# A change to a kernel

A Trainium2 kernel in raw Bass. Each change is traced through the code before it is run; then its result is given, and at the end why.

## The inputs

The reference program's inputs, by name, type and shape:

~~~text
x: float32 [32, 32, 256]
itok_B_0_7: int32 [32]
fside_8xS_0: float32 [8, 32]
itok_B_1_198: int32 [32]
L0_cond_weights: float32 [8, 32, 32]
L0_attn_Wq: float32 [256, 256]
L0_attn_Wkv: float32 [256, 128]
L0_attn_Wo: float32 [256, 256]
L0_attn_bo: float32 [256]
L0_cond2_weights: float32 [200, 32, 32]
L0_ffn_w_gate: float32 [1024, 256]
L0_ffn_w_up: float32 [1024, 256]
L0_ffn_w_down: float32 [256, 1024]
~~~

## The kernel

This version passes the check below. Parts that the changes do not touch are left out, as marked.

~~~python
from contextlib import ExitStack
import numpy as np
import concourse.bass as bass
from concourse import mybir
F32 = mybir.dt.float32
F32R = mybir.dt.float32r
I32 = mybir.dt.int32
BF16 = mybir.dt.bfloat16
ALU = mybir.AluOpType
ACT = mybir.ActivationFunctionType
AX_X = mybir.AxisListType.X
P = 128
B, T, C = 32, 32, 256
H, KVH = 16, 4
HD = C // H
REP = H // KVH
NSUBJ, NCOND = 8, 200
HID = 1024
GB = P // T
NG = B // GB
CG = 2
NCH = NG // CG
CB = CG * GB
CT = CG * P
KT = C // P
RH = REP // 2
MT = HID // P
GD = KVH * HD
KROWS = GD + T + 2 * KVH
GRING = 6
PLAIN = 2
NARROW = (NCH - 2) * MT
WT = 2 * CT
WRING = GRING // 2
WLAST = MT - 1
MASKED = -1.0e38
SUBJ, COND, OWN, HEAD, BATCH = 0, B, 2 * B, 2 * B + 1, 2 * B + 1 + KVH
NUMBER, NSEL, SAME = BATCH + GB, BATCH + GB + 1, BATCH + GB + 3
NHEAD = SAME + T
def tables():
    p = np.arange(P)
    head = (((p // HD) % KVH)[:, None] == np.arange(KVH)).astype(np.float32)
    batch = ((p // T)[:, None] == np.arange(GB)).astype(np.float32)
    number = p[:, None].astype(np.float32)
    nsel = (p[:, None] // T + GB * np.arange(2)).astype(np.float32)
    same = ((p % T)[:, None] == np.arange(T)).astype(np.float32)
    return np.ascontiguousarray(np.concatenate([head, batch, number, nsel, same], axis=1))
def score_rows():
    start = 2.0 ** (-2.0 ** (-(np.log2(H) - 3.0)))
    slopes = np.array([start ** (i + 1) for i in range(H)], np.float32).reshape(REP, KVH)
    s, g = np.arange(T), np.arange(KVH)
    k_mask = np.broadcast_to((s[:, None] == s)[:, None, :], (T, KVH, T))
    k_slope = (g[:, None] == g)[:, :, None] * s.astype(np.float32)
    k_one = np.broadcast_to((g[:, None] == g)[:, :, None], (KVH, KVH, T))
    k = np.concatenate([x.astype(np.float32).reshape(-1, KVH * T) for x in (k_mask, k_slope, k_one)])
    r = np.arange(REP)
    r = (r % RH) * 2 + r // RH
    q_mask = np.broadcast_to(np.where(s[:, None] > s, np.float32(MASKED), np.float32(0))[:, None, :], (T, REP, T))
    q_slope = np.broadcast_to(slopes[r].T[:, :, None], (KVH, REP, T))
    q_t = -slopes[r].T[:, :, None] * s.astype(np.float32)
    q = np.concatenate([x.astype(np.float32).reshape(-1, REP * T) for x in (q_mask, q_slope, q_t)])
    return np.ascontiguousarray(np.tile(np.stack([k, q], axis=1), (1, 1, CB)))
def adaln_attn_ffn(nc, x, header, side, rows, w_cond, w_cond2, w_qkv, w_o, b_o, w_ffn, out):
    ctx = ExitStack()
    with ctx:
        def sb(name, shape, dt=F32):
            return ctx.enter_context(nc.sbuf_tensor(name, shape, dt))
        def bank(name):
            return ctx.enter_context(nc.psum_tensor(name, [P, 512], F32))
        def sem(name):
            return ctx.enter_context(nc.semaphore(name))
        head = sb("head", [P, NHEAD], I32)
        subj = head[:, SUBJ:SUBJ + B]
        tab = head[:].bitcast(F32)
        head_mask = tab[:, HEAD:HEAD + KVH]
        batch_mask = tab[:, BATCH:BATCH + GB]
        number_of_p = tab[:, NUMBER:NUMBER + 1]
        same_c = tab[:, SAME:SAME + T]
        wtab = sb("wtab", [P, 2, T])
        side_sb = sb("side_sb", [NSUBJ, T])
        onehot = sb("onehot", [NSUBJ, CB])
        side_of = sb("side_of", [NSUBJ, CB, T])
        ones = sb("ones", [NSUBJ, P])
        bias_bc = sb("bias_bc", [P, B * T])
        own_side = sb("own_side", [B, T])
        side_rows_all = nc.dram_tensor("side_rows_all", (1, B * T), F32, kind="Internal").ap()
        w1bd = sb("w1bd", [P, NG, GB, T])
# ... lines 88 to 104 left out
        vbd = sb("vbd", [P, 2, CB, KVH, HD])
# ... lines 106 to 109 left out
        pT = sb("pT", [P, 2, CB, P])
        attn = sb("attn", [P, RH, CB, T])
        z_hi = sb("z_hi", [P, KT, NCH * CT], F32R)
        z_lo = sb("z_lo", [P, KT, NCH * CT], F32R)
        th = sb("th", [P, 2, WT])
        silu2 = sb("silu2", [P, 2, WT])
        gated = sb("gated", [P, GRING, CT])
        selected = gated[:, 0:2, :].rearrange("p k (b c) -> p k b c", b=CB)
        g_hi = sb("g_hi", [P, GRING, CT], F32R)
        g_lo = sb("g_lo", [P, GRING, CT], F32R)
        wide = [t[:].rearrange("p (w n) t -> p w (n t)", n=2) for t in (gated, g_hi, g_lo)]
        warm = sb("warm", [P, 512], BF16)
        bank_yz = bank("bank_yz")
        bank_qo = bank("bank_qo")
        bank_kv = bank("bank_kv")
        bank_sp0 = bank("bank_sp0")
        bank_sp1 = bank("bank_sp1")
        bank_gu = [bank("bank_gu0"), bank("bank_gu1")]
        bank_dn = bank("bank_dn")
        ld_head, ld_wtab, ld_side, ld_rows = sem("ld_head"), sem("ld_wtab"), sem("ld_side"), sem("ld_rows")
        got_own, laid_side, ld_bias = sem("got_own"), sem("laid_side"), sem("ld_bias")
        ld_x = [sem(f"ld_x{c}") for c in range(NCH)]
        ld_wqkv = sem("ld_wqkv")
        ld_wo, ld_bo = sem("ld_wo"), sem("ld_bo")
        ld_wf = [sem(f"ld_wf{m}") for m in range(MT)]
        got_w1 = [sem(f"got_w1_{c}") for c in range(NCH)]
        got_w2 = [sem(f"got_w2_{c}") for c in range(NCH)]
        stored = sem("stored")
        pe_sel, pe_bias, pe_y, pe_q, pe_kv = sem("pe_sel"), sem("pe_bias"), sem("pe_y"), sem("pe_q"), sem("pe_kv")
        pe_s, pe_pv = sem("pe_s"), sem("pe_pv")
        pe_wo, pe_z, pe_gu, pe_dn = sem("pe_wo"), sem("pe_z"), sem("pe_gu"), sem("pe_dn")
        pe_gate, pe_up = sem("pe_gate"), sem("pe_up")
        warm_ready, sel_ready, onehot_ready, side_ready = (
            sem("warm_ready"), sem("sel_ready"), sem("onehot_ready"), sem("side_ready"))
        ones_ready = sem("ones_ready")
        w1_ready, y_ready, bd_zeroed = sem("w1_ready"), sem("y_ready"), sem("bd_zeroed")
        kbd_ready, vt_ready = sem("kbd_ready"), sem("vt_ready")
        s_turned, max_ready = sem("s_turned"), sem("max_ready")
        sum_ready, recip_ready, pT_ready = sem("sum_ready"), sem("recip_ready"), sem("pT_ready")
        x1_ready, zlo_ready, silu_ready, gated_ready = (
            sem("x1_ready"), sem("zlo_ready"), sem("silu_ready"), sem("gated_ready"))
        out_ready = sem("out_ready")
        bias_ready = sem("bias_ready")
        q_ready, v_ready, exp_ready, attn_ready = sem("q_ready"), sem("v_ready"), sem("exp_ready"), sem("attn_ready")
        upper_ready = sem("upper_ready")
        yhi_ready, wqkv_high = sem("yhi_ready"), sem("wqkv_high")
        zhi_ready, tanh_ready, ghi_ready, whi_ready = (
            sem("zhi_ready"), sem("tanh_ready"), sem("ghi_ready"), sem("whi_ready"))
        vbd_zeroed, xb_ready, shifted, normed = sem("vbd_zeroed"), sem("xb_ready"), sem("shifted"), sem("normed")
        ylo_ready, wqkv_low, glo_ready, wlo_ready = (
            sem("ylo_ready"), sem("wqkv_low"), sem("glo_ready"), sem("wlo_ready"))
        SEL_BANK = bank_gu[1]
        FIRST_Q = [bank_qo, bank_gu[1]]
        FIRST_WO = [bank_dn, bank_gu[1]]
        FIRST_Z = [bank_yz, bank_qo]
        def score_bank(c, k):
            if c == 1:
                return (bank_sp1, bank_gu[0])[k]
            return (bank_sp0, bank_sp1)[k]
        def pv_bank(c):
            return bank_sp1 if c == 1 else bank_sp0
        LAST_GATE = [bank_gu[0], bank_qo]
        LAST_UP = [bank_gu[1], bank_kv]
        WIDE_DOWN = [bank_dn[:, 0:C], bank_dn[:, C:2 * C], bank_sp0[:, 0:C], bank_sp1[:, 0:C]]
        def halves(c):
            return 2 + c
        def after_first_q(c):
            return 2 + c
# ... lines 178 to 181 left out
        def _(sp):
            def load_x(c):
                g = slice(c * CG, (c + 1) * CG)
                sp.dma_start(x_sb[:, g, :], x_rows[:, g, :]).then_inc(ld_x[c], 16)
            def load_wf(m):
                sp.dma_start(wf[:, m, :], w_ffn[:, m, :]).then_inc(ld_wf[m], 16)
            def load_head():
                sp.dma_start(head[:], header).then_inc(ld_head, 16)
            def load_wtab():
                sp.dma_start(wtab[:], w_cond.rearrange("(k n) c d -> (n c) k d", k=2)).then_inc(ld_wtab, 16)
            def load_wqkv():
                sp.dma_start(wqkv_sb[:], w_qkv).then_inc(ld_wqkv, 16)
            def load_rows():
                sp.dma_start(kx[GD:KROWS].rearrange("p c b g s -> p c (b g s)"),
                             rows[:, 0:1, :].to_broadcast([KROWS - GD, 2, CB * P])).then_inc(ld_rows, 16)
                sp.dma_start(qx[GD:KROWS].rearrange("p c b r j t -> p c (b r j t)"),
                             rows[:, 1:2, :].to_broadcast([KROWS - GD, 2, CB * P])).then_inc(ld_rows, 16)
            def lay_side():
                sp.wait_ge(got_own, 16)
                sp.dma_start(side_rows_all.rearrange("o (b t) -> (o b) t", b=B), own_side[:]).then_inc(laid_side, 16)
            def load_bias():
                sp.wait_ge(laid_side, 16)
                sp.dma_start(bias_bc[:, CT:], side_rows_all[:, CT:].to_broadcast([P, B * T - CT])).then_inc(ld_bias, 16)
            def load_bo():
                sp.dma_start(bo_sb[:], b_o).then_inc(ld_bo, 16)
            def load_wo():
                sp.dma_start(wo_sb[:], w_o).then_inc(ld_wo, 16)
            def blocks2(c):
                sp.wait_ge(ld_head, 16)
                sp.wait_ge(bd_zeroed, 1)
                for b in range(CB):
                    grp, j = c * CG + b // GB, b % GB
                    n = sp.value_load(head[0:1, COND + c * CB + b:COND + c * CB + b + 1])
                    sp.dma_start(w2bd[j * T:(j + 1) * T, grp, j, :],
                                 w_cond2[bass.ds(n, 1)].rearrange("n c d -> (n c) d")).then_inc(got_w2[c], 16)
            def blocks1(c):
                sp.wait_ge(ld_head, 16)
                sp.wait_ge(bd_zeroed, 1)
                for b in range(CB):
                    grp, j = c * CG + b // GB, b % GB
                    n = sp.value_load(head[0:1, SUBJ + c * CB + b:SUBJ + c * CB + b + 1])
                    sp.dma_start(w1bd[j * T:(j + 1) * T, grp, j, :],
                                 w_cond[bass.ds(n, 1)].rearrange("n c d -> (n c) d")).then_inc(got_w1[c], 16)
            load_head()
            load_wtab()
            load_wqkv()
            load_rows()
            blocks1(1)
            lay_side()
            load_bias()
            load_bo()
            load_wf(1)
            load_wo()
            load_wf(2)
            load_x(2)
            load_wf(3)
            load_wf(4)
            load_wf(5)
            load_x(3)
            load_wf(6)
            load_wf(7)
            blocks2(0)
            blocks1(2)
            blocks2(1)
            blocks1(3)
            blocks2(2)
# ... lines 248 to 257 left out
        def _(pool):
# ... lines 259 to 302 left out
            def zero_values():
                pool.memset(vbd[:].rearrange("p c b g d -> p (c b g d)"), 0.0).then_inc(vbd_zeroed, 1)
            def zero_blocks():
                pool.memset(w2bd[:].rearrange("p g b d -> p (g b d)"), 0.0)
                pool.memset(w1bd[:, CG:].rearrange("p g b d -> p (g b d)"), 0.0).then_inc(bd_zeroed, 1)
            gather_side()
            zero_blocks()
            zero_values()
# ... lines 311 to 360 left out
        def _(act):
            def round_weights(m):
                act.wait_ge(ld_wf[m], 16)
                act.copy(wf_hi[:, m, :], wf[:, m, :]).then_inc(whi_ready, 1)
            def round_qkv():
                act.wait_ge(ld_wqkv, 16)
                act.copy(wqkv_hi[:], wqkv_sb[:]).then_inc(wqkv_high, 1)
            def bias_out():
                act.wait_ge(pe_bias, 1)
                act.copy(bias_bc[:, 0:CT], bank_gu[0][:, 0:CT]).then_inc(bias_ready, 1)
            def round_y(c):
                act.wait_ge(y_ready, c + 1)
                if c > PLAIN:
                    act.wait_ge(pe_q, after_first_q(c - 1))
                    act.wait_ge(pe_kv, c)
                act.copy(y_hi[:], yT[:, c % 2]).then_inc(yhi_ready, 1)
            def first_q_out(j):
                act.wait_ge(pe_q, j + 1)
                for r2 in range(2):
                    rows_in = slice(GD * r2, GD * (r2 + 1))
                    last = act.activation(qx[0:GD, 0, :, r2, j, :],
                                          FIRST_Q[j][rows_in, 0:CT].rearrange("p (b t) -> p b t", b=CB),
                                          ACT.Copy, scale=HD ** -0.5)
                if j == RH - 1:
                    last.then_inc(q_ready, 1)
# ... lines 386 to 405 left out
            def v_out(c):
                act.wait_ge(vt_ready, c + 1)
                if c == 0:
                    act.wait_ge(vbd_zeroed, 1)
                if c > 1:
                    act.wait_ge(pe_pv, c - 1)
                for g in range(KVH):
                    src = GD + T * (g // 2)
                    last = act.copy(vbd[T * g:T * (g + 1), c % 2, :, g, :], vt[src:src + T, :, g % 2, :])
                last.then_inc(v_ready, 1)
            def exp(c, k):
                act.wait_ge(shifted, c * CG + k + 1)
                v = sc[:, c % 2, k * GB:(k + 1) * GB, :]
                act.activation(v, v, ACT.Exp).then_inc(exp_ready, 1)
            def a_out(c):
                act.wait_ge(pe_pv, c + 1)
                if c > 0:
                    act.wait_ge(pe_wo, halves(c - 1))
                for k in range(1 if c == 0 else CG):
                    o = pv_bank(c)[GD * k:GD * (k + 1), :].rearrange("p (b r j t) -> p r j b t", b=GB, r=2, j=RH)
                    for r2 in range(2):
                        last = act.copy(attn[GD * r2:GD * (r2 + 1), :, k * GB:(k + 1) * GB, :], o[:, r2])
                last.then_inc(attn_ready, 1)
            def first_z_out(k):
                act.wait_ge(pe_z, k + 1)
                act.copy(z_hi[:, :, k * P:(k + 1) * P],
                         FIRST_Z[k][:, 0:KT * P].rearrange("p (f t) -> p f t", f=KT)).then_inc(zhi_ready, 1)
# ... lines 433 to 448 left out
            def last_tanh(h):
                act.wait_ge(pe_gate, WLAST + h + 1)
                act.activation(th[:, WLAST % 2, h * CT:(h + 1) * CT], LAST_GATE[h][:, 0:CT], ACT.Tanh,
                               scale=0.5).then_inc(tanh_ready, 1)
            def load_x(c):
                g = slice(c * CG, (c + 1) * CG)
                act.dma_start(x_sb[:, g, :], x_rows[:, g, :]).then_inc(ld_x[c], 16)
            def load_side():
                act.dma_start(side_sb[:], side).then_inc(ld_side, 16)
            def load_wf(m):
                act.dma_start(wf[:, m, :], w_ffn[:, m, :]).then_inc(ld_wf[m], 16)
            load_x(0)
            load_side()
            load_x(1)
            load_wf(0)
            bias_out()
            first_q_out(0)
            first_q_out(1)
            v_out(0)
# ... lines 468 to 473 left out
            v_out(1)
            round_weights(1)
            exp(1, 0)
            a_out(0)
            exp(1, 1)
            first_z_out(0)
            first_z_out(1)
# ... lines 481 to 533 left out
            last_tanh(1)
        @block.vector
        def _(dve):
            def select():
                dve.wait_ge(ld_head, 16)
                for kt in range(2):
                    last = dve.scalar_tensor_tensor(
                        out=selected[:, kt],
                        in0=subj[:, 0:CB].unsqueeze(2).to_broadcast([P, CB, T]),
                        scalar=tab[:, NSEL + kt:NSEL + kt + 1],
                        in1=same_c.unsqueeze(1).to_broadcast([P, CB, T]), op0=ALU.is_equal, op1=ALU.mult)
                last.then_inc(sel_ready, 1)
            def spread_selected():
                dve.wait_ge(pe_sel, 1)
                dve.wait_ge(ld_head, 16)
                dve.tensor_tensor(
                    w1bd[:, 0:CG],
                    SEL_BANK[:, 0:CG * T].rearrange("p (g d) -> p g d", g=CG).unsqueeze(2).to_broadcast([P, CG, GB, T]),
                    batch_mask.unsqueeze(1).unsqueeze(3).to_broadcast([P, CG, GB, T]), ALU.mult).then_inc(w1_ready, 1)
            def side_rows():
                shape = [NSUBJ, CB, T]
                dve.wait_ge(onehot_ready, 1)
                dve.wait_ge(ld_side, 16)
                dve.tensor_tensor(side_of[:], onehot[:].unsqueeze(2).to_broadcast(shape),
                                  side_sb[:].unsqueeze(1).to_broadcast(shape), ALU.mult).then_inc(side_ready, 1)
            def y_out(c):
                dve.wait_ge(pe_y, c + 1)
                if c == 0:
                    dve.wait_ge(bias_ready, 1)
                else:
                    dve.wait_ge(ld_bias, 16)
                if c >= 2:
                    dve.wait_ge(pe_q, after_first_q(c - 2))
                    dve.wait_ge(pe_kv, c - 1)
                dve.tensor_tensor(yT[:, c % 2], bank_yz[:].rearrange("p (f t) -> p f t", f=KT),
                                  bias_bc[:, c * CT:(c + 1) * CT].unsqueeze(1).to_broadcast([P, KT, CT]),
                                  ALU.add).then_inc(y_ready, 1)
# ... lines 571 to 577 left out
            def v_turn(c):
                dve.wait_ge(pe_kv, c + 1)
                if c > 0:
                    dve.wait_ge(v_ready, c)
                dve.transpose(vt[GD:P].rearrange("p b h d -> p (b h d)"), bank_kv[GD:P, 0:CT]).then_inc(vt_ready, 1)
# ... lines 583 to 599 left out
            def turn_probs(c, k):
                dve.wait_ge(normed, c * CG + k + 1)
                b = slice(k * GB, (k + 1) * GB)
                dve.transpose(pT[:, c % 2, b, :].rearrange("p b n -> p (b n)"),
                              sc[:, c % 2, b, :].rearrange("p b n -> p (b n)")).then_inc(pT_ready, 1)
            def first_a_upper():
                dve.wait_ge(pe_pv, 1)
                o = pv_bank(0)[GD:P, :].rearrange("p (b r j t) -> p r j b t", b=GB, r=2, j=RH)
                for r2 in range(2):
                    last = dve.tensor_copy(attn[GD * r2:GD * (r2 + 1), :, GB:CB, :], o[:, r2])
                last.then_inc(upper_ready, 1)
            def first_x1_out(k):
                dve.wait_ge(pe_wo, k + 1)
                dve.wait_ge(xb_ready, 1)
                dve.tensor_tensor(x1[:, k], FIRST_WO[k][:, 0:C], x1[:, k], ALU.add).then_inc(x1_ready, 1)
# ... lines 615 to 620 left out
            def first_z_low(k):
                dve.wait_ge(zhi_ready, k + 1)
                cols = slice(k * P, (k + 1) * P)
                dve.tensor_tensor(z_lo[:, :, cols], FIRST_Z[k][:, 0:KT * P].rearrange("p (f t) -> p f t", f=KT),
                                  z_hi[:, :, cols].bitcast(F32), ALU.subtract).then_inc(zlo_ready, 1)
# ... lines 626 to 672 left out
            def fill_warm():
                dve.memset(warm[:], 0.0).then_inc(warm_ready, 1)
            def fill_ones():
                dve.memset(ones[:], 1.0).then_inc(ones_ready, 1)
            def subject_onehot():
                dve.wait_ge(ld_head, 16)
                dve.tensor_scalar(onehot[:], subj[0:NSUBJ, 0:CB], number_of_p[0:NSUBJ], None,
                                  ALU.is_equal).then_inc(onehot_ready, 1)
            fill_warm()
            fill_ones()
            select()
            subject_onehot()
            side_rows()
            spread_selected()
            y_out(0)
            first_k_out()
            v_turn(0)
# ... lines 690 to 696 left out
            turn_probs(0, 0)
            row_max(1, 1)
            turn_probs(0, 1)
            first_a_upper()
            first_x1_out(0)
            first_x1_out(1)
            first_z_low(0)
# ... lines 704 to 759 left out
        def _(pe):
            def keep_warm(n):
                pe.wait_ge(warm_ready, 1)
                for _ in range(n):
                    pe.matmul(bank_kv[:], warm[:, 0:P], warm[:], start=True, stop=True)
            def sel_mm():
                pe.wait_ge(sel_ready, 1)
                pe.wait_ge(ld_wtab, 16)
                for k in range(CG):
                    for kt in range(2):
                        last = pe.matmul(SEL_BANK[:, k * T:(k + 1) * T],
                                         selected[:, kt, k * GB:(k + 1) * GB, :].rearrange("p b c -> p (b c)"),
                                         wtab[:, kt, :], start=(kt == 0), stop=(kt == 1))
                last.then_inc(pe_sel, 1)
            def bias_mm():
                pe.wait_ge(side_ready, 1)
                pe.wait_ge(ones_ready, 1)
                pe.matmul(bank_gu[0][:, 0:CT], ones[:], side_of[:].rearrange("n b d -> n (b d)"),
                          start=True, stop=True).then_inc(pe_bias, 1)
            def y_mm(c):
                pe.wait_ge(ld_x[c], 16)
                if c == 0:
                    pe.wait_ge(w1_ready, 1)
                else:
                    pe.wait_ge(got_w1[c], 16 * CB)
                if 0 < c < 3:
                    pe.wait_ge(y_ready, c)
                if c == 2:
                    pe.wait_ge(zlo_ready, 1)
                if c == 3:
                    pe.wait_ge(zlo_ready, halves(1))
                for k in range(CG):
                    for ft in range(KT):
                        last = pe.matmul(bank_yz[:, ft * CT + k * P:ft * CT + (k + 1) * P],
                                         x_sb[:, c * CG + k, ft * P:(ft + 1) * P],
                                         w1bd[:, c * CG + k].rearrange("p b d -> p (b d)"), start=True, stop=True)
                last.then_inc(pe_y, 1)
# ... lines 797 to 811 left out
            def wait_y(c):
                if c < PLAIN:
                    pe.wait_ge(y_ready, c + 1)
                    pe.wait_ge(ld_wqkv, 16)
                else:
                    pe.wait_ge(ylo_ready, c + 1 - PLAIN)
                    pe.wait_ge(wqkv_low, 1)
            def first_q_mm(j):
                wait_y(0)
                if j == 1:
                    pe.wait_ge(w1_ready, 1)
                plain_y(0, FIRST_Q[j][:, 0:CT], j * P).then_inc(pe_q, 1)
            def q_mm(c):
                wait_y(c)
# ... lines 826 to 834 left out
            def kv_mm(c):
                wait_y(c)
                if c > 0:
                    pe.wait_ge(kbd_ready, c)
                    pe.wait_ge(vt_ready, c)
                (plain_y if c < PLAIN else split_y)(c, bank_kv[:, 0:CT], C).then_inc(pe_kv, 1)
            def score_mm(c, k):
                pe.wait_ge(ld_rows, 32)
                pe.wait_ge(q_ready, c + 1)
                pe.wait_ge(kbd_ready, c + 1)
                if c == 1 and k == 0:
                    pe.wait_ge(s_turned, 2)
                if c == 1 and k == 1:
                    pe.wait_ge(bias_ready, 1)
                if c == 2 and k == 0:
                    pe.wait_ge(attn_ready, 1)
                    pe.wait_ge(upper_ready, 1)
                if c == 2 and k == 1:
                    pe.wait_ge(attn_ready, 2)
                if c == 3:
                    pe.wait_ge(attn_ready, 3)
                    pe.wait_ge(s_turned, 6)
                for b in range(GB):
                    last = pe.matmul(score_bank(c, k)[:, b * P:(b + 1) * P],
                                     kx[0:KROWS, c % 2, k * GB + b].rearrange("p g s -> p (g s)"),
                                     qx[0:KROWS, c % 2, k * GB + b].rearrange("p r j t -> p (r j t)"),
                                     start=True, stop=True)
                last.then_inc(pe_s, 1)
            def pv_mm(c):
                pe.wait_ge(pT_ready, (c + 1) * CG)
                pe.wait_ge(v_ready, c + 1)
                pe.wait_ge(s_turned, (c + 1) * CG)
                for b in range(GB):
                    for k in range(CG):
                        last = pe.matmul(pv_bank(c)[GD * k:GD * (k + 1), b * P:(b + 1) * P],
                                         vbd[:, c % 2, k * GB + b].rearrange("p g d -> p (g d)"),
                                         pT[:, c % 2, k * GB + b, :], start=True, stop=True, skip_group_check=True)
                last.then_inc(pe_pv, 1)
            def first_wo_mm(k):
                pe.wait_ge((attn_ready, upper_ready)[k], 1)
                pe.wait_ge(ld_wo, 16)
                if k == 1:
                    pe.wait_ge(q_ready, 1)
                for j in range(RH):
                    last = pe.matmul(FIRST_WO[k][:, 0:C],
                                     attn[:, j, k * GB:(k + 1) * GB, :].rearrange("p b t -> p (b t)"),
                                     wo_sb[:, j, :], start=(j == 0), stop=(j == RH - 1))
                last.then_inc(pe_wo, 1)
            def wo_mm(c):
                pe.wait_ge(attn_ready, c + 1)
                pe.wait_ge(q_ready, c + 1)
                if c == 1:
                    pe.wait_ge(zlo_ready, 2)
# ... lines 888 to 914 left out
            def up_mm(i):
# ... lines 916 to 918 left out
                if i == 0:
                    pe.wait_ge(s_turned, 4)
                if i == 1:
                    pe.wait_ge(x1_ready, 2)
                if i > 1:
                    pe.wait_ge(gated_ready, i - 1)
                for n in range(2):
# ... lines 926 to 983 left out
                                 wf[:, WLAST, 2 * C:3 * C], start=False, stop=True, skip_group_check=True)
                if k > 0:
                    last.then_inc(pe_dn, 1)
            for _ in range(12):
                keep_warm(1)
            sel_mm()
            bias_mm()
            y_mm(0)
            first_q_mm(0)
            kv_mm(0)
            first_q_mm(1)
            y_mm(1)
# ... lines 996 to 998 left out
            kv_mm(1)
            score_mm(1, 0)
            score_mm(1, 1)
            pv_mm(0)
            first_wo_mm(0)
            first_wo_mm(1)
            first_z_mm(0)
# ... lines 1006 to 1062 left out
def kernel(**inputs):
    import concourse.bacc as bacc
    from concourse.bass_utils import run_bass_kernel_spmd
    def lay(a):
        return np.ascontiguousarray(a)
    a = {k: np.asarray(v) for k, v in inputs.items()}
    x = a["x"].reshape(B * T, C)
    tab = tables().view(np.int32)
    ids = [np.broadcast_to(a[n], (P, B)).astype(np.int32) for n in ("itok_B_0_7", "itok_B_1_198")]
    ids.append(np.tile(a["itok_B_0_7"].astype(np.int32), P // B)[:, None])
    w_qkv = np.concatenate([a["L0_attn_Wq"], a["L0_attn_Wkv"]], axis=1).reshape(KT, P, C + P)
    gate_up = [a[n].reshape(MT, P, KT, P).transpose(3, 0, 2, 1).reshape(P, MT, C)
               for n in ("L0_ffn_w_gate", "L0_ffn_w_up")]
    down = a["L0_ffn_w_down"].reshape(C, MT, P).transpose(2, 1, 0)
    arrays = {
        "x": lay(x),
        "header": lay(np.concatenate(ids + [tab], axis=1)),
        "side": lay(a["fside_8xS_0"]),
        "rows": score_rows(),
        "w_cond": lay(a["L0_cond_weights"]),
        "w_cond2": lay(a["L0_cond2_weights"]),
        "w_qkv": lay(w_qkv.transpose(1, 0, 2)),
        "w_o": lay(a["L0_attn_Wo"].reshape(KT, P, C).transpose(1, 0, 2)),
# ... lines 1086 to 1089 left out
    aps = [nc.dram_tensor(f"in_{k}", v.shape, mybir.dt.from_np(v.dtype), kind="ExternalInput").ap()
           for k, v in arrays.items()]
    out = nc.dram_tensor("out_x", (B * T, C), F32, kind="ExternalOutput").ap()
# ... lines 1093 to 1096 left out
~~~

## The check

Each version is built for the chip and then run in the instruction-level simulator with its race detector on. The run must end, and the outputs must be finite and agree with the reference within bounds. A version can fail by a data race, a semaphore race, a deadlock, NaN or inf, wrong values, a read of memory that it has not written, or a refusal by the build. The simulator fills memory that was never written with NaN and refuses most reads of bytes that still belong to an earlier tile.

## Change 1, to the kernel above

~~~diff
--- before.py
+++ after.py
@@ -34,17 +34,18 @@
 WRING = GRING // 2
 WLAST = MT - 1
 MASKED = -1.0e38
-SUBJ, COND, OWN, HEAD, BATCH = 0, B, 2 * B, 2 * B + 1, 2 * B + 1 + KVH
-NUMBER, NSEL, SAME = BATCH + GB, BATCH + GB + 1, BATCH + GB + 3
-NHEAD = SAME + T
+SUBJ, COND, OWN, MINE = 0, B, 2 * B, 2 * B + 1
+SIDE = MINE + 2 * CG
+HEAD = SIDE + T
+BATCH, NUMBER, EACH = HEAD + KVH, HEAD + KVH + GB, HEAD + KVH + GB + 1
+NHEAD = EACH + NSUBJ
 def tables():
     p = np.arange(P)
     head = (((p // HD) % KVH)[:, None] == np.arange(KVH)).astype(np.float32)
     batch = ((p // T)[:, None] == np.arange(GB)).astype(np.float32)
     number = p[:, None].astype(np.float32)
-    nsel = (p[:, None] // T + GB * np.arange(2)).astype(np.float32)
-    same = ((p % T)[:, None] == np.arange(T)).astype(np.float32)
-    return np.ascontiguousarray(np.concatenate([head, batch, number, nsel, same], axis=1))
+    each = np.broadcast_to(np.arange(NSUBJ, dtype=np.float32), (P, NSUBJ))
+    return np.ascontiguousarray(np.concatenate([head, batch, number, each], axis=1))
 def score_rows():
     start = 2.0 ** (-2.0 ** (-(np.log2(H) - 3.0)))
     slopes = np.array([start ** (i + 1) for i in range(H)], np.float32).reshape(REP, KVH)
@@ -60,7 +61,7 @@
     q_t = -slopes[r].T[:, :, None] * s.astype(np.float32)
     q = np.concatenate([x.astype(np.float32).reshape(-1, REP * T) for x in (q_mask, q_slope, q_t)])
     return np.ascontiguousarray(np.tile(np.stack([k, q], axis=1), (1, 1, CB)))
-def adaln_attn_ffn(nc, x, header, side, rows, w_cond, w_cond2, w_qkv, w_o, b_o, w_ffn, out):
+def adaln_attn_ffn(nc, x, header, side, rows, w_rep, w_cond, w_cond2, w_qkv, w_o, b_o, w_ffn, out):
     ctx = ExitStack()
     with ctx:
         def sb(name, shape, dt=F32):
@@ -75,11 +76,14 @@
         head_mask = tab[:, HEAD:HEAD + KVH]
         batch_mask = tab[:, BATCH:BATCH + GB]
         number_of_p = tab[:, NUMBER:NUMBER + 1]
-        same_c = tab[:, SAME:SAME + T]
-        wtab = sb("wtab", [P, 2, T])
-        side_sb = sb("side_sb", [NSUBJ, T])
-        onehot = sb("onehot", [NSUBJ, CB])
-        side_of = sb("side_of", [NSUBJ, CB, T])
+        each_subj = tab[:, EACH:EACH + NSUBJ]
+        side_sb = tab[0:NSUBJ, SIDE:SIDE + T]
+        mine = head[:, MINE:MINE + 2 * CG]
+        wrep = sb("wrep", [P, NSUBJ, T])
+        is_mine = sb("is_mine", [P, 2 * CG, NSUBJ])
+        own_w1 = sb("own_w1", [P, CG, T])
+        onehot = sb("onehot", [NSUBJ, 2 * CB])
+        side_of = sb("side_of", [NSUBJ, 2 * CB, T])
         ones = sb("ones", [NSUBJ, P])
         bias_bc = sb("bias_bc", [P, B * T])
         own_side = sb("own_side", [B, T])
@@ -114,7 +118,7 @@
         th = sb("th", [P, 2, WT])
         silu2 = sb("silu2", [P, 2, WT])
         gated = sb("gated", [P, GRING, CT])
-        selected = gated[:, 0:2, :].rearrange("p k (b c) -> p k b c", b=CB)
+        picked = gated[:, 0:CG, :].rearrange("p g (n d) -> p g n d", n=NSUBJ)
         g_hi = sb("g_hi", [P, GRING, CT], F32R)
         g_lo = sb("g_lo", [P, GRING, CT], F32R)
         wide = [t[:].rearrange("p (w n) t -> p w (n t)", n=2) for t in (gated, g_hi, g_lo)]
@@ -126,7 +130,7 @@
         bank_sp1 = bank("bank_sp1")
         bank_gu = [bank("bank_gu0"), bank("bank_gu1")]
         bank_dn = bank("bank_dn")
-        ld_head, ld_wtab, ld_side, ld_rows = sem("ld_head"), sem("ld_wtab"), sem("ld_side"), sem("ld_rows")
+        ld_head, ld_wrep, ld_rows = sem("ld_head"), sem("ld_wrep"), sem("ld_rows")
         got_own, laid_side, ld_bias = sem("got_own"), sem("laid_side"), sem("ld_bias")
         ld_x = [sem(f"ld_x{c}") for c in range(NCH)]
         ld_wqkv = sem("ld_wqkv")
@@ -135,12 +139,12 @@
         got_w1 = [sem(f"got_w1_{c}") for c in range(NCH)]
         got_w2 = [sem(f"got_w2_{c}") for c in range(NCH)]
         stored = sem("stored")
-        pe_sel, pe_bias, pe_y, pe_q, pe_kv = sem("pe_sel"), sem("pe_bias"), sem("pe_y"), sem("pe_q"), sem("pe_kv")
+        pe_bias, pe_y, pe_q, pe_kv = sem("pe_bias"), sem("pe_y"), sem("pe_q"), sem("pe_kv")
         pe_s, pe_pv = sem("pe_s"), sem("pe_pv")
         pe_wo, pe_z, pe_gu, pe_dn = sem("pe_wo"), sem("pe_z"), sem("pe_gu"), sem("pe_dn")
         pe_gate, pe_up = sem("pe_gate"), sem("pe_up")
-        warm_ready, sel_ready, onehot_ready, side_ready = (
-            sem("warm_ready"), sem("sel_ready"), sem("onehot_ready"), sem("side_ready"))
+        warm_ready, onehot_ready, side_ready = sem("warm_ready"), sem("onehot_ready"), sem("side_ready")
+        mine_ready, picked_ready, own_ready = sem("mine_ready"), sem("picked_ready"), sem("own_ready")
         ones_ready = sem("ones_ready")
         w1_ready, y_ready, bd_zeroed = sem("w1_ready"), sem("y_ready"), sem("bd_zeroed")
         kbd_ready, vt_ready = sem("kbd_ready"), sem("vt_ready")
@@ -151,16 +155,16 @@
         out_ready = sem("out_ready")
         bias_ready = sem("bias_ready")
         q_ready, v_ready, exp_ready, attn_ready = sem("q_ready"), sem("v_ready"), sem("exp_ready"), sem("attn_ready")
-        upper_ready = sem("upper_ready")
         yhi_ready, wqkv_high = sem("yhi_ready"), sem("wqkv_high")
         zhi_ready, tanh_ready, ghi_ready, whi_ready = (
             sem("zhi_ready"), sem("tanh_ready"), sem("ghi_ready"), sem("whi_ready"))
         vbd_zeroed, xb_ready, shifted, normed = sem("vbd_zeroed"), sem("xb_ready"), sem("shifted"), sem("normed")
         ylo_ready, wqkv_low, glo_ready, wlo_ready = (
             sem("ylo_ready"), sem("wqkv_low"), sem("glo_ready"), sem("wlo_ready"))
-        SEL_BANK = bank_gu[1]
+        BIAS_BANK = [bank_gu[0], bank_dn]
         FIRST_Q = [bank_qo, bank_gu[1]]
-        FIRST_WO = [bank_dn, bank_gu[1]]
+        FIRST_PV = [bank_sp0, bank_gu[1]]
+        FIRST_WO = [bank_dn, bank_sp0]
         FIRST_Z = [bank_yz, bank_qo]
         def score_bank(c, k):
             if c == 1:
@@ -187,8 +191,6 @@
                 sp.dma_start(wf[:, m, :], w_ffn[:, m, :]).then_inc(ld_wf[m], 16)
             def load_head():
                 sp.dma_start(head[:], header).then_inc(ld_head, 16)
-            def load_wtab():
-                sp.dma_start(wtab[:], w_cond.rearrange("(k n) c d -> (n c) k d", k=2)).then_inc(ld_wtab, 16)
             def load_wqkv():
                 sp.dma_start(wqkv_sb[:], w_qkv).then_inc(ld_wqkv, 16)
             def load_rows():
@@ -201,7 +203,7 @@
                 sp.dma_start(side_rows_all.rearrange("o (b t) -> (o b) t", b=B), own_side[:]).then_inc(laid_side, 16)
             def load_bias():
                 sp.wait_ge(laid_side, 16)
-                sp.dma_start(bias_bc[:, CT:], side_rows_all[:, CT:].to_broadcast([P, B * T - CT])).then_inc(ld_bias, 16)
+                sp.dma_start(bias_bc[:, 2 * CT:], side_rows_all[:, 2 * CT:].to_broadcast([P, B * T - 2 * CT])).then_inc(ld_bias, 16)
             def load_bo():
                 sp.dma_start(bo_sb[:], b_o).then_inc(ld_bo, 16)
             def load_wo():
@@ -223,25 +225,23 @@
                     sp.dma_start(w1bd[j * T:(j + 1) * T, grp, j, :],
                                  w_cond[bass.ds(n, 1)].rearrange("n c d -> (n c) d")).then_inc(got_w1[c], 16)
             load_head()
-            load_wtab()
             load_wqkv()
             load_rows()
-            blocks1(1)
+            blocks2(0)
+            load_wo()
+            load_wf(1)
             lay_side()
             load_bias()
             load_bo()
-            load_wf(1)
-            load_wo()
             load_wf(2)
+            load_wf(3)
+            blocks1(2)
             load_x(2)
-            load_wf(3)
             load_wf(4)
             load_wf(5)
             load_x(3)
             load_wf(6)
             load_wf(7)
-            blocks2(0)
-            blocks1(2)
             blocks2(1)
             blocks1(3)
             blocks2(2)
@@ -304,7 +304,7 @@
                 pool.memset(vbd[:].rearrange("p c b g d -> p (c b g d)"), 0.0).then_inc(vbd_zeroed, 1)
             def zero_blocks():
                 pool.memset(w2bd[:].rearrange("p g b d -> p (g b d)"), 0.0)
-                pool.memset(w1bd[:, CG:].rearrange("p g b d -> p (g b d)"), 0.0).then_inc(bd_zeroed, 1)
+                pool.memset(w1bd[:, 2 * CG:].rearrange("p g b d -> p (g b d)"), 0.0).then_inc(bd_zeroed, 1)
             gather_side()
             zero_blocks()
             zero_values()
@@ -365,9 +365,9 @@
             def round_qkv():
                 act.wait_ge(ld_wqkv, 16)
                 act.copy(wqkv_hi[:], wqkv_sb[:]).then_inc(wqkv_high, 1)
-            def bias_out():
-                act.wait_ge(pe_bias, 1)
-                act.copy(bias_bc[:, 0:CT], bank_gu[0][:, 0:CT]).then_inc(bias_ready, 1)
+            def bias_out(c):
+                act.wait_ge(pe_bias, c + 1)
+                act.copy(bias_bc[:, c * CT:(c + 1) * CT], BIAS_BANK[c][:, 0:CT]).then_inc(bias_ready, 1)
             def round_y(c):
                 act.wait_ge(y_ready, c + 1)
                 if c > PLAIN:
@@ -408,7 +408,7 @@
                 if c == 0:
                     act.wait_ge(vbd_zeroed, 1)
                 if c > 1:
-                    act.wait_ge(pe_pv, c - 1)
+                    act.wait_ge(pe_pv, c)
                 for g in range(KVH):
                     src = GD + T * (g // 2)
                     last = act.copy(vbd[T * g:T * (g + 1), c % 2, :, g, :], vt[src:src + T, :, g % 2, :])
@@ -417,15 +417,14 @@
                 act.wait_ge(shifted, c * CG + k + 1)
                 v = sc[:, c % 2, k * GB:(k + 1) * GB, :]
                 act.activation(v, v, ACT.Exp).then_inc(exp_ready, 1)
+            def first_a_out(k):
+                act.wait_ge(pe_pv, k + 1)
+                act.copy(attn[:, :, k * GB:(k + 1) * GB, :],
+                         FIRST_PV[k][:, 0:CT].rearrange("p (b j t) -> p j b t", b=GB, j=RH)).then_inc(attn_ready, 1)
             def a_out(c):
-                act.wait_ge(pe_pv, c + 1)
-                if c > 0:
-                    act.wait_ge(pe_wo, halves(c - 1))
-                for k in range(1 if c == 0 else CG):
-                    o = pv_bank(c)[GD * k:GD * (k + 1), :].rearrange("p (b r j t) -> p r j b t", b=GB, r=2, j=RH)
-                    for r2 in range(2):
-                        last = act.copy(attn[GD * r2:GD * (r2 + 1), :, k * GB:(k + 1) * GB, :], o[:, r2])
-                last.then_inc(attn_ready, 1)
+                act.wait_ge(pe_pv, halves(c))
+                act.wait_ge(pe_wo, halves(c - 1))
+                act.copy(attn[:], pv_bank(c)[:].rearrange("p (b j t) -> p j b t", b=CB, j=RH)).then_inc(attn_ready, 1)
             def first_z_out(k):
                 act.wait_ge(pe_z, k + 1)
                 act.copy(z_hi[:, :, k * P:(k + 1) * P],
@@ -453,15 +452,16 @@
             def load_x(c):
                 g = slice(c * CG, (c + 1) * CG)
                 act.dma_start(x_sb[:, g, :], x_rows[:, g, :]).then_inc(ld_x[c], 16)
-            def load_side():
-                act.dma_start(side_sb[:], side).then_inc(ld_side, 16)
+            def load_wrep():
+                act.dma_start(wrep[:], w_rep).then_inc(ld_wrep, 16)
             def load_wf(m):
                 act.dma_start(wf[:, m, :], w_ffn[:, m, :]).then_inc(ld_wf[m], 16)
+            load_wrep()
             load_x(0)
-            load_side()
             load_x(1)
             load_wf(0)
-            bias_out()
+            bias_out(0)
+            bias_out(1)
             first_q_out(0)
             first_q_out(1)
             v_out(0)
@@ -474,7 +474,8 @@
             v_out(1)
             round_weights(1)
             exp(1, 0)
-            a_out(0)
+            first_a_out(0)
+            first_a_out(1)
             exp(1, 1)
             first_z_out(0)
             first_z_out(1)
@@ -534,32 +535,39 @@
             last_tanh(1)
         @block.vector
         def _(dve):
-            def select():
+            def subject_mask():
                 dve.wait_ge(ld_head, 16)
-                for kt in range(2):
-                    last = dve.scalar_tensor_tensor(
-                        out=selected[:, kt],
-                        in0=subj[:, 0:CB].unsqueeze(2).to_broadcast([P, CB, T]),
-                        scalar=tab[:, NSEL + kt:NSEL + kt + 1],
-                        in1=same_c.unsqueeze(1).to_broadcast([P, CB, T]), op0=ALU.is_equal, op1=ALU.mult)
-                last.then_inc(sel_ready, 1)
-            def spread_selected():
-                dve.wait_ge(pe_sel, 1)
-                dve.wait_ge(ld_head, 16)
+                dve.tensor_tensor(is_mine[:], mine.unsqueeze(2).to_broadcast([P, 2 * CG, NSUBJ]),
+                                  each_subj.unsqueeze(1).to_broadcast([P, 2 * CG, NSUBJ]),
+                                  ALU.is_equal).then_inc(mine_ready, 1)
+            def pick_w1(c):
+                g = slice(c * CG, (c + 1) * CG)
+                shape = [P, CG, NSUBJ, T]
+                dve.wait_ge(mine_ready, 1)
+                dve.wait_ge(ld_wrep, 16)
+                if c > 0:
+                    dve.wait_ge(own_ready, c)
+                dve.tensor_tensor(picked, wrep[:].unsqueeze(1).to_broadcast(shape),
+                                  is_mine[:, g].unsqueeze(3).to_broadcast(shape), ALU.mult).then_inc(picked_ready, 1)
+                dve.wait_ge(picked_ready, c + 1)
+                if c > 0:
+                    dve.wait_ge(w1_ready, c)
+                dve.tensor_reduce(own_w1[:], picked.rearrange("p g n d -> p g d n"), AX_X,
+                                  ALU.add).then_inc(own_ready, 1)
+                dve.wait_ge(own_ready, c + 1)
                 dve.tensor_tensor(
-                    w1bd[:, 0:CG],
-                    SEL_BANK[:, 0:CG * T].rearrange("p (g d) -> p g d", g=CG).unsqueeze(2).to_broadcast([P, CG, GB, T]),
+                    w1bd[:, g], own_w1[:].unsqueeze(2).to_broadcast([P, CG, GB, T]),
                     batch_mask.unsqueeze(1).unsqueeze(3).to_broadcast([P, CG, GB, T]), ALU.mult).then_inc(w1_ready, 1)
-            def side_rows():
+            def side_rows(c):
+                b = slice(c * CB, (c + 1) * CB)
                 shape = [NSUBJ, CB, T]
                 dve.wait_ge(onehot_ready, 1)
-                dve.wait_ge(ld_side, 16)
-                dve.tensor_tensor(side_of[:], onehot[:].unsqueeze(2).to_broadcast(shape),
-                                  side_sb[:].unsqueeze(1).to_broadcast(shape), ALU.mult).then_inc(side_ready, 1)
+                dve.tensor_tensor(side_of[:, b], onehot[:, b].unsqueeze(2).to_broadcast(shape),
+                                  side_sb.unsqueeze(1).to_broadcast(shape), ALU.mult).then_inc(side_ready, 1)
             def y_out(c):
                 dve.wait_ge(pe_y, c + 1)
-                if c == 0:
-                    dve.wait_ge(bias_ready, 1)
+                if c < 2:
+                    dve.wait_ge(bias_ready, c + 1)
                 else:
                     dve.wait_ge(ld_bias, 16)
                 if c >= 2:
@@ -602,12 +610,6 @@
                 b = slice(k * GB, (k + 1) * GB)
                 dve.transpose(pT[:, c % 2, b, :].rearrange("p b n -> p (b n)"),
                               sc[:, c % 2, b, :].rearrange("p b n -> p (b n)")).then_inc(pT_ready, 1)
-            def first_a_upper():
-                dve.wait_ge(pe_pv, 1)
-                o = pv_bank(0)[GD:P, :].rearrange("p (b r j t) -> p r j b t", b=GB, r=2, j=RH)
-                for r2 in range(2):
-                    last = dve.tensor_copy(attn[GD * r2:GD * (r2 + 1), :, GB:CB, :], o[:, r2])
-                last.then_inc(upper_ready, 1)
             def first_x1_out(k):
                 dve.wait_ge(pe_wo, k + 1)
                 dve.wait_ge(xb_ready, 1)
@@ -676,14 +678,16 @@
                 dve.memset(ones[:], 1.0).then_inc(ones_ready, 1)
             def subject_onehot():
                 dve.wait_ge(ld_head, 16)
-                dve.tensor_scalar(onehot[:], subj[0:NSUBJ, 0:CB], number_of_p[0:NSUBJ], None,
+                dve.tensor_scalar(onehot[:], subj[0:NSUBJ, 0:2 * CB], number_of_p[0:NSUBJ], None,
                                   ALU.is_equal).then_inc(onehot_ready, 1)
             fill_warm()
             fill_ones()
-            select()
+            subject_mask()
+            pick_w1(0)
             subject_onehot()
-            side_rows()
-            spread_selected()
+            side_rows(0)
+            side_rows(1)
+            pick_w1(1)
             y_out(0)
             first_k_out()
             v_turn(0)
@@ -697,7 +701,6 @@
             turn_probs(0, 0)
             row_max(1, 1)
             turn_probs(0, 1)
-            first_a_upper()
             first_x1_out(0)
             first_x1_out(1)
             first_z_low(0)
@@ -761,25 +764,17 @@
             def keep_warm(n):
                 pe.wait_ge(warm_ready, 1)
                 for _ in range(n):
-                    pe.matmul(bank_kv[:], warm[:, 0:P], warm[:], start=True, stop=True)
-            def sel_mm():
-                pe.wait_ge(sel_ready, 1)
-                pe.wait_ge(ld_wtab, 16)
-                for k in range(CG):
-                    for kt in range(2):
-                        last = pe.matmul(SEL_BANK[:, k * T:(k + 1) * T],
-                                         selected[:, kt, k * GB:(k + 1) * GB, :].rearrange("p b c -> p (b c)"),
-                                         wtab[:, kt, :], start=(kt == 0), stop=(kt == 1))
-                last.then_inc(pe_sel, 1)
-            def bias_mm():
-                pe.wait_ge(side_ready, 1)
+                    pe.matmul(bank_sp1[:], warm[:, 0:P], warm[:], start=True, stop=True)
+            def bias_mm(c):
+                pe.wait_ge(side_ready, c + 1)
                 pe.wait_ge(ones_ready, 1)
-                pe.matmul(bank_gu[0][:, 0:CT], ones[:], side_of[:].rearrange("n b d -> n (b d)"),
+                pe.matmul(BIAS_BANK[c][:, 0:CT], ones[:],
+                          side_of[:, c * CB:(c + 1) * CB].rearrange("n b d -> n (b d)"),
                           start=True, stop=True).then_inc(pe_bias, 1)
             def y_mm(c):
                 pe.wait_ge(ld_x[c], 16)
-                if c == 0:
-                    pe.wait_ge(w1_ready, 1)
+                if c < 2:
+                    pe.wait_ge(w1_ready, c + 1)
                 else:
                     pe.wait_ge(got_w1[c], 16 * CB)
                 if 0 < c < 3:
@@ -818,8 +813,6 @@
                     pe.wait_ge(wqkv_low, 1)
             def first_q_mm(j):
                 wait_y(0)
-                if j == 1:
-                    pe.wait_ge(w1_ready, 1)
                 plain_y(0, FIRST_Q[j][:, 0:CT], j * P).then_inc(pe_q, 1)
             def q_mm(c):
                 wait_y(c)
@@ -847,12 +840,11 @@
                 if c == 1 and k == 1:
                     pe.wait_ge(bias_ready, 1)
                 if c == 2 and k == 0:
-                    pe.wait_ge(attn_ready, 1)
-                    pe.wait_ge(upper_ready, 1)
+                    pe.wait_ge(x1_ready, 2)
                 if c == 2 and k == 1:
-                    pe.wait_ge(attn_ready, 2)
+                    pe.wait_ge(attn_ready, 3)
                 if c == 3:
-                    pe.wait_ge(attn_ready, 3)
+                    pe.wait_ge(attn_ready, 4)
                     pe.wait_ge(s_turned, 6)
                 for b in range(GB):
                     last = pe.matmul(score_bank(c, k)[:, b * P:(b + 1) * P],
@@ -860,28 +852,42 @@
                                      qx[0:KROWS, c % 2, k * GB + b].rearrange("p r j t -> p (r j t)"),
                                      start=True, stop=True)
                 last.then_inc(pe_s, 1)
+            def pv_group(c, batches, dst):
+                n = RH * T
+                for k, b in enumerate(batches):
+                    for r2 in range(2):
+                        last = pe.matmul(dst[GD * r2:GD * (r2 + 1), k * n:(k + 1) * n],
+                                         vbd[:, c % 2, b].rearrange("p g d -> p (g d)"),
+                                         pT[:, c % 2, b, r2 * n:(r2 + 1) * n], start=True, stop=True,
+                                         skip_group_check=True)
+                return last
+            def first_pv_mm(k):
+                pe.wait_ge(pT_ready, k + 1)
+                pe.wait_ge(v_ready, 1)
+                if k == 0:
+                    pe.wait_ge(s_turned, 1)
+                else:
+                    pe.wait_ge(q_ready, 1)
+                pv_group(0, range(k * GB, (k + 1) * GB), FIRST_PV[k]).then_inc(pe_pv, 1)
             def pv_mm(c):
                 pe.wait_ge(pT_ready, (c + 1) * CG)
                 pe.wait_ge(v_ready, c + 1)
                 pe.wait_ge(s_turned, (c + 1) * CG)
-                for b in range(GB):
-                    for k in range(CG):
-                        last = pe.matmul(pv_bank(c)[GD * k:GD * (k + 1), b * P:(b + 1) * P],
-                                         vbd[:, c % 2, k * GB + b].rearrange("p g d -> p (g d)"),
-                                         pT[:, c % 2, k * GB + b, :], start=True, stop=True, skip_group_check=True)
-                last.then_inc(pe_pv, 1)
+                pv_group(c, range(CB), pv_bank(c)).then_inc(pe_pv, 1)
             def first_wo_mm(k):
-                pe.wait_ge((attn_ready, upper_ready)[k], 1)
+                pe.wait_ge(attn_ready, k + 1)
                 pe.wait_ge(ld_wo, 16)
-                if k == 1:
-                    pe.wait_ge(q_ready, 1)
+                if k == 0:
+                    pe.wait_ge(bias_ready, 2)
+                else:
+                    pe.wait_ge(attn_ready, 1)
                 for j in range(RH):
                     last = pe.matmul(FIRST_WO[k][:, 0:C],
                                      attn[:, j, k * GB:(k + 1) * GB, :].rearrange("p b t -> p (b t)"),
                                      wo_sb[:, j, :], start=(j == 0), stop=(j == RH - 1))
                 last.then_inc(pe_wo, 1)
             def wo_mm(c):
-                pe.wait_ge(attn_ready, c + 1)
+                pe.wait_ge(attn_ready, halves(c))
                 pe.wait_ge(q_ready, c + 1)
                 if c == 1:
                     pe.wait_ge(zlo_ready, 2)
@@ -919,7 +925,7 @@
                 if i == 0:
                     pe.wait_ge(s_turned, 4)
                 if i == 1:
-                    pe.wait_ge(x1_ready, 2)
+                    pe.wait_ge(attn_ready, 2)
                 if i > 1:
                     pe.wait_ge(gated_ready, i - 1)
                 for n in range(2):
@@ -984,11 +990,14 @@
                                  wf[:, WLAST, 2 * C:3 * C], start=False, stop=True, skip_group_check=True)
                 if k > 0:
                     last.then_inc(pe_dn, 1)
-            for _ in range(12):
+            for _ in range(9):
                 keep_warm(1)
-            sel_mm()
-            bias_mm()
             y_mm(0)
+            bias_mm(0)
+            bias_mm(1)
+            keep_warm(1)
+            keep_warm(1)
+            keep_warm(1)
             first_q_mm(0)
             kv_mm(0)
             first_q_mm(1)
@@ -999,7 +1008,8 @@
             kv_mm(1)
             score_mm(1, 0)
             score_mm(1, 1)
-            pv_mm(0)
+            first_pv_mm(0)
+            first_pv_mm(1)
             first_wo_mm(0)
             first_wo_mm(1)
             first_z_mm(0)
@@ -1068,8 +1078,11 @@
     a = {k: np.asarray(v) for k, v in inputs.items()}
     x = a["x"].reshape(B * T, C)
     tab = tables().view(np.int32)
-    ids = [np.broadcast_to(a[n], (P, B)).astype(np.int32) for n in ("itok_B_0_7", "itok_B_1_198")]
-    ids.append(np.tile(a["itok_B_0_7"].astype(np.int32), P // B)[:, None])
+    subj, cond = (a[n].astype(np.int32) for n in ("itok_B_0_7", "itok_B_1_198"))
+    side = a["fside_8xS_0"]
+    ids = [np.broadcast_to(subj, (P, B)), np.broadcast_to(cond, (P, B)), np.tile(subj, P // B)[:, None],
+           np.repeat(subj.reshape(NG, GB)[0:2 * CG].T, T, axis=0),
+           np.tile(side.astype(np.float32).view(np.int32), (P // NSUBJ, 1))]
     w_qkv = np.concatenate([a["L0_attn_Wq"], a["L0_attn_Wkv"]], axis=1).reshape(KT, P, C + P)
     gate_up = [a[n].reshape(MT, P, KT, P).transpose(3, 0, 2, 1).reshape(P, MT, C)
                for n in ("L0_ffn_w_gate", "L0_ffn_w_up")]
@@ -1077,8 +1090,9 @@
     arrays = {
         "x": lay(x),
         "header": lay(np.concatenate(ids + [tab], axis=1)),
-        "side": lay(a["fside_8xS_0"]),
+        "side": lay(side),
         "rows": score_rows(),
+        "w_rep": lay(np.tile(a["L0_cond_weights"].transpose(1, 0, 2).reshape(T, NSUBJ * T), (GB, 1))),
         "w_cond": lay(a["L0_cond_weights"]),
         "w_cond2": lay(a["L0_cond2_weights"]),
         "w_qkv": lay(w_qkv.transpose(1, 0, 2)),
~~~

### Trace

1. The diff, hunk by hunk.
- Header constants: `MINE`, `SIDE`, `EACH` come in; `NSEL`, `SAME` go.
- Buffers: `wrep`, `is_mine`, `own_w1` are new, `onehot` and `side_of` double, `side_sb` becomes a view of `head`, and `picked` aliases `gated[:, 0:2]`.
- Semaphores: `ld_wtab`, `ld_side`, `pe_sel`, `sel_ready`, `upper_ready` go; `ld_wrep`, `mine_ready`, `picked_ready`, `own_ready` come.
- Banks: `BIAS_BANK` (gu0, dn), `FIRST_PV` (sp0, gu1), `FIRST_WO` (dn, sp0); warm-up moves to sp1.
- SP: `load_wtab` and `blocks1(1)` go, other loads reorder, `load_bias` starts at `2 * CT`. Pool: zeroing of `w1bd` starts at group 4.
- ACT: `bias_out(c)`, `first_a_out(k)`, new counts in `v_out` and `a_out`, `load_wrep`.
- DVE: `subject_mask`, `pick_w1`, `side_rows(c)`; `first_a_upper` goes.
- PE: `bias_mm(c)`, `pv_group`, `first_pv_mm`, new waits in `y_mm`, `score_mm`, `wo_mm`, `up_mm`.
- Host: header, `side`, `w_rep`.

2. Header. OWN=64, MINE=65, SIDE=69, HEAD=101, BATCH=105, NUMBER=109, EACH=110, NHEAD=118. Host widths are 32+32+1+4+32=101, then 4+4+1+8=17, total 118. `subj.reshape(8, 4)[0:4].T` repeated 32 times gives row p, column g = subj[4g + p//32], the batch of partition p in group g. The tiled `side` puts rows 0..7 on partitions 0..7, bits kept. Every index agrees.

3. Is `wrep` filled correctly? The host array is (c, n, d) reshaped to (32, 256) and tiled to (128, 256), so partition p holds c = p%32, with n then d along the row. `wrep` is [128, 8, 32], the same row order and 1024 bytes per partition. But `act.dma_start(wrep[:], w_rep)` pairs a three-dimensional destination with a two-dimensional source. Other printed DMAs match ranks, some by an explicit `rearrange`. The element counts and order are equal. The Trainium skill does not say whether a builder demands equal shapes, so a possible refusal stays open here.

4. `pick_w1(0)`. `subject_mask` waits `ld_head`, then writes 4x8 flags; its inputs are int32 and fp32, and the Vector engine computes in fp32 with integer operands converted, exact for 0..7. `picked` is [P, 2, 8, 32], 256 columns per slot, equal to CT. The product waits `mine_ready` 1 and `ld_wrep` 16; the reduce waits `picked_ready` 1; the spread waits `own_ready` 1. The skill's VectorE page says DRAIN does not make a same-engine read after write safe; each such pair here has its semaphore. The reduction runs along the free dimension, innermost n, which is legal. One of eight terms is nonzero, so the sum is exact.

5. `pick_w1(1)`. Overwriting `picked` waits `own_ready` 1, overwriting `own_w1` waits `w1_ready` 1. Groups 2 and 3 are written whole, zeros included, through `batch_mask`, so dropping Pool's memset and `blocks1(1)` leaves no unwritten byte. `y_mm(1)` waits `w1_ready` 2. `blocks1(2)` starts at group 4, zeroed under `bd_zeroed`. Later writes to `gated` come after the `own_ready` 2 wait in DVE order; `gate` is left out. Closed for the printed lines.

6. Side rows and bias. `onehot` covers 16 batches and waits `ld_head`, which also covers `side_sb`. `side_ready` reaches 1 and 2; `bias_mm(0)` fills gu0, `bias_mm(1)` fills dn. `bias_out` gives `bias_ready` 1, 2, both increments from ACT in order. `y_out(0)` waits 1, `y_out(1)` waits 2, later chunks wait `ld_bias`, whose DMA starts at column 512, where chunk 2 starts. No gap and no overlap.

7. Can the start deadlock? DVE runs `pick_w1(0)`, both side rows, `pick_w1(1)`, then `y_out(0)`. PE runs `y_mm(0)`, both biases, three warm matmuls, then `first_q_mm(0)`, waiting `y_ready` 1. DVE needs nothing from PE before `y_out(0)`, and that needs only `pe_y` 1 and `bias_ready` 1. ACT's two `bias_out` calls depend only on PE. On SP, `blocks2(0)` waits Pool's `bd_zeroed`, and `lay_side` waits `got_own`; `gather_side` is left out, but it precedes the zeroing as before. No printed cycle appears.

8. Warm-up on sp1. It has no reader; the first consumer is `score_mm(0, 1)`, whose matmul is later on PE. The TensorE page states that matmuls start and complete in program order. The call list partly left out is not judged.

9. First PV. `first_pv_mm(0)` writes sp0 after `pT_ready` 1 and `s_turned` 1; the score(0, 0) reads come before that through the probability chain. `first_pv_mm(1)` writes gu1 after `q_ready` 1, given at the end of `first_q_out(1)`, the reader of gu1. With n=64, batch k fills columns 64k..64k+63 and r2 chooses partitions 0..63 or 64..127. The first halves end at column 256, a full chunk at 512, one bank. Could `start=True` ruin a neighbour? The PSUM page says it clears bits, not data; nothing accumulates here.

10. Output shape. `first_a_out(k)` reads (b=4, j=2, t=32) = 256 columns into `attn[:, :, 4k:4k+4, :]`. Partition 64*r2 + g*16 + d is what the old copies produced. `a_out(c)` reads 8x2x32=512. Values agree.

11. Counts. `pe_pv`: firsts 1 and 2, chunk 1 gives 3, chunk 3 gives 5. `a_out(1)` waits 3, `a_out(3)` waits 5. `v_out(2)` reuses slot 0 after 2, `v_out(3)` reuses slot 1 after 3. `attn_ready`: 1, 2, then 3 from `a_out(1)`; `wo_mm(1)` waits 3, `wo_mm(3)` waits 5. `a_out(1)` overwrites `attn` after `pe_wo` 2, both first WO matmuls. Is pT slot 0 free for chunk 2? DVE has passed `first_x1_out(1)`, hence `pe_wo` 2, hence both first PVs.

12. Bank reuse.
- dn: `first_wo_mm(0)` waits `bias_ready` 2.
- sp0: `first_wo_mm(1)` waits `attn_ready` 2, above the 1 that frees it; `score_mm(2, 0)` waits `x1_ready` 2, the last reader.
- sp1: `score_mm(2, 1)` waits `attn_ready` 3, from `a_out(1)`.
- Chunk 3 waits 4, after `a_out(2)` read sp0, and `s_turned` 6 for sp1.
- gu0: `score_mm(1, 1)` waits `bias_ready` 1.
- gu1: `up_mm(1)` waits `attn_ready` 2, which is the new reader `first_a_out(1)`.
No bank is left without its wait.

13. ACT order: both `first_a_out` precede `exp(1, 1)`. The old `a_out(0)` stood there too and needed both halves of the probabilities, so no dependence is added. `upper_ready` has no remaining printed user.

14. Space: growth is near 2.2 KB per partition; the total cannot be formed because of omitted buffers.

15. Weighing: the synchronisation, banks and values all close. The riskiest new access is `picked` over `gated`, closed by `dve.wait_ge(own_ready, c + 1)`. The one open point is the rank mismatch in the `wrep` DMA, possible but unsupported by any rule. A pass is the forecast, with a build refusal as the main alternative.

Verdict before the run: it passes the check (chance of passing: 73 in 100).

### Result

The version passed the check.

## Why change 1 passed

A near version failed with a data race:

~~~text
RaceCondition: Single-core race (core 0)
WRITE(w1bd) without proper synchronization with prior op WRITE(w1bd) which is Pool instruction #7, but this WRITE is only synchronized with Pool instructions through #4.
Prior Instruction I-437 :  PL Memset out=[dt.float32@w1bd_set+256:[[1024, 128], [1, 768]]] mode=Const constant=0  update:S[bd_zeroed]++1
Current Instruction I-812 : DVE TensorTensor wait:S[own_ready]>=2 out=[dt.float32@w1bd_set+256:[[1024, 128], [1, 256]]] in=[dt.float32@own_w1_set:[[64, 128], [32, 2], [0, 4], [1, 32]], dt.float32@head_set+105:[[118, 128], [0, 2], [1, 4], [0, 32]]] op=AluOpType.mult  update:S[w1_ready]++1
~~~

From that version to this one:

~~~diff
--- before.py
+++ after.py
@@ -305,5 +305,5 @@
             def zero_blocks():
                 pool.memset(w2bd[:].rearrange("p g b d -> p (g b d)"), 0.0)
-                pool.memset(w1bd[:, CG:].rearrange("p g b d -> p (g b d)"), 0.0).then_inc(bd_zeroed, 1)
+                pool.memset(w1bd[:, 2 * CG:].rearrange("p g b d -> p (g b d)"), 0.0).then_inc(bd_zeroed, 1)
             gather_side()
             zero_blocks()
~~~

The easiest place to break is group 2 and 3 of `w1bd`, whose writer moves from SP's `blocks1(1)` to DVE's `pick_w1(1)`. The removed SP path waited `bd_zeroed` before writing. `pick_w1` waits only `mine_ready`, `ld_wrep`, `picked_ready`, `own_ready` and `w1_ready`, none raised by the Pool memset.

The near version kept `w1bd[:, CG:]`. Its message shows that memset at offset 256 with 768 elements, groups 2 to 7, and the DVE product I-812 at offset 256 with 256 elements, groups 2 and 3. Both write the same bytes, and the DVE write is synchronized with Pool only through #4, while the memset is #7. A late memset could erase the picked weights (not run on a chip).

`pool.memset(w1bd[:, 2 * CG:]...)` starts at group 4, offset 512, so the two writers are disjoint. The product writes all four blocks of each group, zeros included through `batch_mask`, so groups 2 and 3 need no memset. Groups 4 to 7 are still zeroed before `blocks1(2)` and `blocks1(3)`, which wait `bd_zeroed`.

The rule comes from the message: two engines' writes to the same bytes need an ordering. The code meets it by removing the overlap.

The trace in hindsight. The forecast was right. Step 5 comes nearest: it finds groups 2 and 3 written whole by DVE and group 4 zeroed for `blocks1(2)`. It argues only that no byte stays unwritten; it never asks whether the Pool memset and the DVE write overlap unordered, and step 15 names `picked` as the riskiest access instead.

Step 14 says "near 2.2 KB"; the printed buffers grow by a net 2,120 bytes. 

The pass settles step 3's doubt: the build accepts the `wrep` DMA with unequal ranks. Steps 5, 8, 11 and 12 rest in part on left-out lines: `gate`, missing call lists, `up_mm` and `wo_mm`.

To carry over. When a region's writer moves to another engine and the old writer's wait goes with it, compare the region with every memset that still covers it: either the ranges must be disjoint or the new writer must wait for the memset.
